# Three conditioned transformer blocks followed by a bidirectional Mamba block

A Trainium2 kernel in Tile, and a series of changes to it. Each change is traced through the code, then its result is given.

The first half runs three attention and MLP layers over eight batch items, interleaving the generators `prep`, `attend` and `post`, and stores the result to DRAM as `x_mid`. The second half is a bidirectional Mamba layer: `prep3` computes the scan inputs, `recur` runs 64 turns per direction with one scan each, and `post3` applies the output projection and gated MLP. `run_interleaved` steps the live generators in the order `recur`, `post3`, `prep3` once per turn, `paced` spreads the steps of `post3` and `prep3` over turns, and `todo` holds `recur`'s delayed `scan`, `sums` and `take` calls. In that half `tc.manual_schedule` lists the tensor, vector, scalar and gpsimd engines, so each issues its instructions in code order. Data waits are generated from tile accesses, and a tile whose tag has no free slot makes its first writer wait until an earlier tile of the tag is released.

## The inputs

The reference program's inputs, by name, type and shape:

~~~text
x: float32 [8, 512, 256]
cond_1024: float32 [8, 256]
mask_BxS_bk1: bool [8, 512]
L0_cond_Wq: float32 [256, 256]
L0_cond_bq: float32 [256]
L0_cond_Wk: float32 [256, 256]
L0_cond_bk: float32 [256]
L0_cond_Wv: float32 [256, 256]
L0_cond_bv: float32 [256]
L0_cond_Wo: float32 [256, 256]
L0_cond_bo: float32 [256]
L0_cond_Wln1: float32 [256, 512]
L0_cond_bln1: float32 [512]
L0_cond_Wln2: float32 [256, 512]
L0_cond_bln2: float32 [512]
L0_cond_W1: float32 [256, 1024]
L0_cond_b1: float32 [1024]
L0_cond_W2: float32 [1024, 256]
L0_cond_b2: float32 [256]
L1_cond_W_mod: float32 [256, 1536]
L1_cond_b_mod: float32 [1536]
L1_cond_W_qkv: float32 [256, 3072]
L1_cond_W_out: float32 [1024, 256]
L1_cond_b_out: float32 [256]
L1_cond_W1: float32 [256, 1024]
L1_cond_b1: float32 [1024]
L1_cond_W2: float32 [1024, 256]
L1_cond_b2: float32 [256]
L2_cond_qkv_w: float32 [768, 256]
L2_cond_qkv_b: float32 [768]
L2_cond_proj_w: float32 [256, 256]
L2_cond_proj_b: float32 [256]
L2_cond_fc1_w: float32 [1024, 256]
L2_cond_fc1_b: float32 [1024]
L2_cond_fc2_w: float32 [256, 1024]
L2_cond_fc2_b: float32 [256]
L2_cond_ada_w: float32 [1536, 256]
L2_cond_ada_b: float32 [1536]
L3_cond_norm1_w: float32 [256]
L3_cond_norm1_b: float32 [256]
L3_cond_norm2_w: float32 [256]
L3_cond_norm2_b: float32 [256]
L3_cond_adaln1_W: float32 [256, 768]
L3_cond_adaln1_b: float32 [768]
L3_cond_adaln2_W: float32 [256, 768]
L3_cond_adaln2_b: float32 [768]
L3_cond_in_proj_W: float32 [256, 1024]
L3_cond_conv_w: float32 [512, 1, 4]
L3_cond_conv_b: float32 [512]
L3_cond_x_proj_W: float32 [512, 80]
L3_cond_dt_proj_W: float32 [16, 512]
L3_cond_dt_proj_b: float32 [512]
L3_cond_A_log: float32 [512, 32]
L3_cond_Dp: float32 [512]
L3_cond_out_proj_W: float32 [512, 256]
L3_cond_w1: float32 [256, 384]
L3_cond_w2: float32 [256, 384]
L3_cond_w3: float32 [384, 256]
~~~

## The kernel

This version passes the check below.

~~~python
from contextlib import ExitStack
import concourse.bass as bass
import concourse.tile as tile
from concourse import mybir
from concourse._compat import with_exitstack
F32 = mybir.dt.float32
U8 = mybir.dt.uint8
AF = mybir.ActivationFunctionType
ALU = mybir.AluOpType
AX = mybir.AxisListType
PSUM = bass.MemoryType.PSUM
B, L, D = 8, 512, 256
N_STATE, D_IN, DT_RANK = 32, 512, 16
N_Q, N_G = D_IN // 32, N_STATE // 4
NEG = 1.0e9
C_ID, C_MEAN, C_EM, C_E32, C_E64 = 0, 128, 256, 384, 896
C_BASE, C_END = 256, 1408
_VECS = [
    ("bmod0", 8), ("bq0", 4), ("bk0", 4), ("bo0", 2), ("b10", 8), ("b20", 2),
    ("bmod1", 12), ("bo1", 2), ("b11", 8), ("b21", 2),
    ("bmod2", 12), ("bq2", 4), ("bk2", 4), ("bo2", 2), ("b12", 8), ("b22", 2),
    ("bmod3", 12), ("n1w", 2), ("n1b", 2), ("n2w", 2), ("n2b", 2),
    ("convw", 16), ("convb", 4), ("dtb", 4), ("Dp", 4),
]
VEC = {}
for _n, _k in _VECS:
    VEC[_n] = (sum(k for _, k in VEC.values()), _k)
N_VEC = sum(k for _, k in _VECS)
class Cfg:
    def __init__(self, layer, hd, pad, n_groups, eps, gelu, mods):
        self.layer, self.hd, self.pad, self.n_groups = layer, hd, pad, n_groups
        self.hpc = 128 // pad
        self.nh = 4 * self.hpc
        self.qscale = float(hd) ** -0.5
        self.eps, self.gelu = eps, gelu
        self.sh1, self.sc1, self.g1, self.sh2, self.sc2, self.g2 = mods
CFGS = [
    Cfg(0, 16, 32, 1, 1e-5, AF.Gelu, (2, 0, None, 6, 4, None)),
    Cfg(1, 64, 64, 2, 1e-5, AF.Gelu, (0, 2, 4, 6, 8, 10)),
    Cfg(2, 16, 32, 1, 1e-6, AF.Gelu_apprx_tanh, (0, 2, 4, 6, 8, 10)),
]
def run_interleaved(*gens):
    live = list(gens)
    while live:
        live = [g for g in live if next(g, "end") != "end"]
def paced(gen, n, first=0):
    yield from (None for _ in range(first))
    turns = 0.0
    for _ in gen:
        turns += n
        while turns >= 1.0:
            turns -= 1.0
            yield None
@with_exitstack
def dit_mamba_kernel(ctx: ExitStack, tc: tile.TileContext, t, out):
    nc = tc.nc
    cpool = ctx.enter_context(tc.tile_pool(name="cpool", bufs=1))
    base = cpool.tile([128, C_BASE], F32, tag="base", name="base")
    nc.sync.dma_start(base, t["cst"][:, 0:C_BASE])
    ident = base[:, C_ID : C_ID + 128]
    mean_w = base[:, C_MEAN : C_MEAN + 128]
    vec = cpool.tile([128, N_VEC], F32, tag="vec", name="vec")
    nc.sync.dma_start(vec, t["vec"])
    eps_t = {}
    for e in (1e-5, 1e-6):
        eps_t[e] = cpool.tile([128, 1], F32, tag=f"eps{e}", name="eps_t")
        nc.vector.memset(eps_t[e], e)
    def vcol(name, i):
        o, k = VEC[name]
        assert i < k
        return vec[:, o + i : o + i + 1]
    dram = ctx.enter_context(tc.tile_pool(name="dram", bufs=1, space=bass.MemoryType.DRAM))
    x_mid = [dram.tile([D, L], F32, tag=f"xm{b}", name="x_mid") for b in range(B)]
    modT = []
    for l, n in enumerate((8, 12, 12, 12)):
        modT.append(cpool.tile([128, n, B], F32, tag=f"mod{l}", name="modT"))
    cT = cpool.tile([128, 2, B], F32, tag="cT", name="cT")
    sT = cpool.tile([128, 2, B], F32, tag="sT", name="sT")
    sc3 = [cpool.tile([128, 2, B], F32, tag=f"sc3{i}", name="sc3") for i in range(2)]
    sh3 = [cpool.tile([128, 2, B], F32, tag=f"sh3{i}", name="sh3") for i in range(2)]
    def use_exp_ln():
        with tc.high_priority():
            tc.keep_in_program_order(nc.scalar.preload_act_table_set("natural_log_exp_and_others"))
    def layernorm(x, sc, sh, eps, hpool, tmp, ps, sq_tag="sq", fine=False):
        mu = ps()
        for k in range(2):
            nc.tensor.matmul(mu, mean_w, x[:, k, :], start=k == 0, stop=k == 1)
        if fine:
            yield None
        h = hpool.tile([128, 2, L], F32, tag="h", name="h")
        nc.vector.tensor_tensor(h, x, mu[:, None, :].to_broadcast([128, 2, L]), ALU.subtract)
        yield None
        sq = tmp.tile([128, 2, L], F32, tag=sq_tag, name="sq")
        nc.scalar.activation(sq, h, AF.Square)
        if fine:
            yield None
        var = ps()
        for k in range(2):
            nc.tensor.matmul(var, mean_w, sq[:, k, :], start=k == 0, stop=k == 1)
        yield None
        r = tmp.tile([128, L], F32, tag="rstd", name="rstd")
        nc.scalar.activation(r, var, AF.Ln, bias=eps_t[eps])
        nc.scalar.activation(r, r, AF.Exp, scale=-0.5)
        yield None
        nc.gpsimd.tensor_tensor(h, h, r[:, None, :].to_broadcast([128, 2, L]), ALU.mult)
        for k in range(2):
            nc.gpsimd.tensor_scalar(h[:, k, :], h[:, k, :], sc(k), sh(k), ALU.mult, ALU.add)
        yield h
    def col(tile_, c0, b):
        return lambda k: tile_[:, c0 + k, b : b + 1]
    with ExitStack() as actx:
        apool = actx.enter_context(tc.tile_pool(name="apool", bufs=1))
        a2 = actx.enter_context(tc.tile_pool(name="a2", bufs=2))
        ps = actx.enter_context(tc.tile_pool(name="ps", bufs=8, space=PSUM))
        def bank(name="bank"):
            return ps.tile([128, L], F32, tag="s", name=name)
        xb = [apool.tile([128, 2, L], F32, tag=f"x{b}", name="xt") for b in range(B)]
        def load_x(b):
            nc.sync.dma_start(
                xb[b], t["xT"][:, b * L : (b + 1) * L].rearrange("(k p) n -> p k n", p=128)
            )
        nc.sync.dma_start(cT, t["cT"].rearrange("(k p) n -> p k n", p=128))
        nc.scalar.activation(sT, cT, AF.Silu)
        use_exp_ln()
        def modulation(l):
            n = modT[l].shape[1]
            mp = bank()
            src = cT if l == 0 else sT
            half = n // 2
            for i in range(2):
                w = apool.tile([128, 2, half * 128], F32, tag="g", name="wmod")
                c0 = i * half * 128
                nc.scalar.dma_start(
                    w, t[f"wmod{l}"][:, c0 : c0 + half * 128].rearrange("(k p) m -> p k m", p=128)
                )
                for m in range(half):
                    o = (i * half + m) * B
                    for k in range(2):
                        nc.tensor.matmul(
                            mp[:, o : o + B], w[:, k, m * 128 : (m + 1) * 128], src[:, k, :],
                            start=k == 0, stop=k == 1,
                        )
            o = VEC[f"bmod{l}"][0]
            nc.vector.tensor_tensor(
                modT[l],
                mp[:, 0 : n * B].rearrange("p (m b) -> p m b", b=B),
                vec[:, o : o + n, None].to_broadcast([128, n, B]),
                ALU.add,
            )
            for c0 in (0, 4) if l == 0 else (2, 8):
                nc.vector.tensor_scalar(
                    modT[l][:, c0 : c0 + 2, :], modT[l][:, c0 : c0 + 2, :], 1.0, None, ALU.add
                )
        one17 = apool.tile([128, 1], F32, tag="one17", name="one17")
        nc.vector.tensor_reduce(one17, ident.rearrange("p (j d) -> p d j", d=32)[:, 17, :], AX.X, ALU.add)
        for l in (0, 2):
            o, n = VEC[f"bk{l}"]
            nc.vector.tensor_tensor(
                vec[:, o : o + n], vec[:, o : o + n], one17.to_broadcast([128, n]), ALU.add
            )
        modulation(0)
        load_x(0)
        W = {}
        def load_attn(cfg, g=0):
            l = cfg.layer
            n = 1536 if l == 1 else 1280
            w = apool.tile([128, 2, n], F32, tag="wqkv", name="wqkv")
            src = t[f"wqkv{l}"].rearrange("(k p) m -> p k m", p=128)
            for i in range(3):
                o, m = i * 512, min(512, n - i * 512)
                o_src = i * 1024 + g * 512 if l == 1 else o
                nc.sync.dma_start(w[:, :, o : o + m], src[:, :, o_src : o_src + m])
            W["qkv"] = w
            if l != 1:
                bv = apool.tile([128, D], F32, tag="bv", name="bv")
                nc.sync.dma_start(bv, t[f"bv{l}"].to_broadcast([128, D]))
                W["bv"] = bv
        def load_out(cfg):
            l = cfg.layer
            nco = 4 * cfg.n_groups
            for name, shape, tag in (
                (f"wo{l}", [128, nco, D], "wo"),
                (f"w1{l}", [128, 2, 1024], "w1"),
                (f"w2{l}", [128, 8, D], "w2"),
            ):
                w = apool.tile(shape, F32, tag=tag, name="w_" + tag)
                nc.sync.dma_start(w, t[name].rearrange("(k p) m -> p k m", p=128))
                W[tag] = w
        load_attn(CFGS[0])
        acst = apool.tile([128, C_END - C_BASE], F32, tag="acst", name="acst")
        nc.sync.dma_start(acst, t["cst"][:, C_BASE:C_END])
        def cst(col0, i, n):
            o = col0 - C_BASE + i
            return acst[:, o : o + n]
        for b in range(1, 3):
            load_x(b)
        load_out(CFGS[0])
        for b in range(3, B):
            load_x(b)
        for l in range(1, 4):
            modulation(l)
        for i, (w, bias, s0, h0) in enumerate((("n1w", "n1b", 2, 0), ("n2w", "n2b", 8, 6))):
            ow, ob = VEC[w][0], VEC[bias][0]
            bw = vec[:, ow : ow + 2, None].to_broadcast([128, 2, B])
            bb = vec[:, ob : ob + 2, None].to_broadcast([128, 2, B])
            s = modT[3][:, s0 : s0 + 2, :]
            nc.vector.tensor_tensor(sc3[i], s, bw, ALU.mult)
            nc.vector.tensor_tensor(sh3[i], s, bb, ALU.mult)
            nc.vector.tensor_tensor(sh3[i], sh3[i], modT[3][:, h0 : h0 + 2, :], ALU.add)
        vt = [apool.tile([128, 2048], F32, tag=f"vt{i}", name="vt") for i in range(2)]
        negp = [apool.tile([128, 4, 128], F32, tag=f"negp{i}", name="negp") for i in range(2)]
        for i in range(2):
            nc.gpsimd.memset(negp[i], 0.0)
        def clear_v(v):
            nc.gpsimd.memset(v, 0.0)
            nc.gpsimd.memset(v.rearrange("p (n d) -> p n d", d=32)[:, :, 16:17], 1.0)
        for i in range(2):
            clear_v(vt[i])
        class Unit:
            def __init__(self, idx, cfg, b, g):
                self.idx, self.cfg, self.b, self.g = idx, cfg, b, g
                self.first = b == 0 and g == 0
                self.last = b == B - 1 and g == cfg.n_groups - 1
        units = []
        for cfg in CFGS:
            for b in range(B):
                for g in range(cfg.n_groups):
                    units.append(Unit(len(units), cfg, b, g))
        h_of = {}
        def rows(cfg, j):
            return slice(j * cfg.pad, (j + 1) * cfg.pad)
        def prep(u):
            cfg, b, l = u.cfg, u.b, u.cfg.layer
            if l == 1 or (u.first and l > 0):
                load_attn(cfg, u.g)
            if u.g == 0:
                mod = modT[l]
                for h in layernorm(xb[b], col(mod, cfg.sc1, b), col(mod, cfg.sh1, b), cfg.eps, a2, apool, bank):
                    yield
                h_of[b] = h
            h = h_of[b]
            w = W["qkv"]
            u.qT = a2.tile([128, 4, L], F32, tag="qT", name="qT")
            u.kT = a2.tile([128, 4, L], F32, tag="kT", name="kT")
            if l == 2:
                m8 = a2.tile([128, L], U8, tag="m8", name="m8")
                nc.sync.dma_start(m8, t["mask"][:, b * L : (b + 1) * L].to_broadcast([128, L]))
                mq = apool.tile([128, L], F32, tag="mq", name="mq")
                nc.gpsimd.tensor_scalar(mq, m8, cfg.qscale, 0.0, ALU.mult, ALU.add)
                mk = apool.tile([1, L], F32, tag="mk", name="mk")
                nc.gpsimd.tensor_scalar(mk, m8[0:1, :], -1.0, NEG / cfg.qscale, ALU.add, ALU.mult)
            for c in range(4):
                pp = []
                for i in range(2):
                    p = bank()
                    pp.append(p)
                    o = i * 512 + c * 128
                    masked = l == 2 and i == 1
                    for k in range(2):
                        nc.tensor.matmul(
                            p, w[:, k, o : o + 128], h[:, k, :],
                            start=k == 0, stop=k == 1 and not masked,
                        )
                    if masked:
                        nc.tensor.matmul(p, cst(C_EM, 0, 128)[0:1, :], mk, start=False, stop=True)
                pq, pk = pp
                if l == 0:
                    nc.vector.tensor_scalar(
                        u.qT[:, c, :], pq, vcol("bq0", c), cfg.qscale, ALU.add, ALU.mult
                    )
                elif l == 1:
                    nc.vector.tensor_scalar(u.qT[:, c, :], pq, cfg.qscale, None, ALU.mult)
                else:
                    nc.vector.scalar_tensor_tensor(
                        u.qT[:, c, :], pq, vcol("bq2", c), mq, ALU.add, ALU.mult
                    )
                if l == 1:
                    nc.scalar.copy(u.kT[:, c, :], pk)
                else:
                    nc.scalar.activation(u.kT[:, c, :], pk, AF.Identity, bias=vcol(f"bk{l}", c))
                yield
            v = vt[u.idx % 2]
            if l == 2 and b < 2:
                clear_v(v)
            u.v = v.rearrange("p (t h d) -> p t h d", t=4, d=cfg.pad)
            nv = 512 if l == 1 else 256
            for half in range(2):
                for i in range(2):
                    p = bank()
                    tt = half * 2 + i
                    for k in range(2):
                        nc.tensor.matmul(
                            p[:, 0:nv], h[:, k, tt * 128 : (tt + 1) * 128], w[:, k, 1024 : 1024 + nv],
                            start=k == 0, stop=k == 1,
                        )
                    pv = p[:, 0:nv].rearrange("p (h d) -> p h d", d=cfg.hd)
                    if l == 1:
                        nc.scalar.copy(u.v[:, tt, :, :], pv)
                    else:
                        nc.vector.tensor_tensor(
                            u.v[:, tt, :, 0 : cfg.hd], pv,
                            W["bv"].rearrange("p (h d) -> p h d", d=cfg.hd), ALU.add,
                        )
                yield
        ot_of = {}
        def attend_q(u):
            cfg, nh = u.cfg, u.cfg.nh
            ot = a2.tile([128, 4, L], F32, tag="ot", name="ot", bufs=3)
            ot_of[u.b, u.g] = ot
            negm = a2.tile([128, 4, nh], F32, tag="negm", name="negm")
            sums = a2.tile([128, 4, nh], F32, tag="sums", name="sums")
            turn, weigh = [], []
            def transposes(pr):
                pt = a2.tile([128, 2, L], F32, tag="p", name="pt", bufs=4)
                for jj in range(2):
                    tp = bank("tp")
                    for kt in range(4):
                        sl = slice(kt * 128, (kt + 1) * 128)
                        nc.tensor.transpose(tp[:, sl], pr[:, jj, sl], ident)
                    nc.vector.tensor_copy(pt[:, jj, :], tp)
                return pt
            def weighted(c, j0, qt, o, pt):
                for kt in range(4):
                    for jj in range(2):
                        nc.tensor.matmul(
                            o[rows(cfg, j0 + jj), qt * 128 : (qt + 1) * 128],
                            u.v[:, kt, c * cfg.hpc + j0 + jj, :],
                            pt[:, jj, kt * 128 : (kt + 1) * 128],
                            start=kt == 0, stop=kt == 3,
                        )
                if qt == 3 and j0 + 2 == cfg.hpc:
                    nc.scalar.copy(ot[:, c, :], o)
            def advance(n_turn, n_weigh):
                while len(turn) > n_turn:
                    *at, pr = turn.pop(0)
                    weigh.append((*at, transposes(pr)))
                while len(weigh) > n_weigh:
                    weighted(*weigh.pop(0))
            for c in range(4):
                o = bank("o")
                for j0 in range(0, cfg.hpc, 2):
                    h0 = c * cfg.hpc + j0
                    for qt in range(4):
                        ss = [bank("s") for _ in range(2)]
                        for jj in range(2):
                            r = rows(cfg, j0 + jj)
                            nc.tensor.matmul(
                                ss[jj], u.qT[r, c, qt * 128 : (qt + 1) * 128], u.kT[r, c, :],
                                start=True, stop=True,
                            )
                        pr = a2.tile([128, 2, L], F32, tag="p", name="pr", bufs=4)
                        for jj in range(2):
                            h = h0 + jj
                            nm = negm[:, qt, h : h + 1]
                            nc.vector.tensor_reduce(nm, ss[jj], AX.X, ALU.max, negate=True)
                            nc.scalar.activation(
                                pr[:, jj, :], ss[jj], AF.Exp, bias=nm, accum_out=sums[:, qt, h : h + 1]
                            )
                        advance(0, 1)
                        turn.append((c, j0, qt, o, pr))
                        yield
            advance(0, 0)
            rec = a2.tile([128, 4, nh], F32, tag="rec", name="rec")
            nc.vector.reciprocal(rec, sums)
            p = bank()
            for qt in range(4):
                nc.tensor.matmul(
                    p[0:nh, qt * 128 : (qt + 1) * 128], rec[:, qt, :], ident, start=True, stop=True
                )
            recT = apool.tile([nh, L], F32, tag="y", name="recT")
            nc.vector.tensor_copy(recT, p[0:nh, :])
            yield
            for c in range(4):
                p = bank()
                nc.tensor.matmul(p, cst(C_E64, c * 128, 128)[0:nh, :], recT, start=True, stop=True)
                nc.vector.tensor_tensor(ot[:, c, :], ot[:, c, :], p, ALU.mult)
                yield
        def attend_k(u):
            cfg = u.cfg
            ot = a2.tile([128, 4, L], F32, tag="ot", name="ot", bufs=3)
            ot_of[u.b, u.g] = ot
            q2 = {}
            def largest(c, qt):
                ss = [bank("s") for _ in range(4)]
                for j in range(4):
                    r = rows(cfg, j)
                    nc.tensor.matmul(
                        ss[j], u.qT[r, c, qt * 128 : (qt + 1) * 128], u.kT[r, c, :], start=True, stop=True
                    )
                for j in range(4):
                    i = 32 * j + 17
                    nc.vector.tensor_reduce(
                        negp[c % 2][:, qt, i : i + 1], ss[j], AX.X, ALU.max, negate=True
                    )
            def extend(c):
                p = bank()
                for qt in range(4):
                    nc.tensor.transpose(p[:, qt * 128 : (qt + 1) * 128], negp[c % 2][:, qt, :], ident)
                q2[c] = a2.tile([128, L], F32, tag="q2", name="q2")
                nc.vector.tensor_tensor(q2[c], u.qT[:, c, :], p, ALU.add)
            def scores(c, kt):
                ss = [bank("st") for _ in range(4)]
                for j in range(4):
                    r = rows(cfg, j)
                    nc.tensor.matmul(
                        ss[j], u.kT[r, c, kt * 128 : (kt + 1) * 128], q2[c][r, :], start=True, stop=True
                    )
                pt = [a2.tile([128, 2, L], F32, tag="p", name="pt", bufs=4) for _ in range(2)]
                for j in range(4):
                    nc.scalar.activation(pt[j // 2][:, j % 2, :], ss[j], AF.Exp)
                return pt
            def weigh(c, kt, o, pt):
                for j in range(4):
                    nc.tensor.matmul(
                        o[rows(cfg, j), :], u.v[:, kt, c * 4 + j, :], pt[j // 2][:, j % 2, :],
                        start=kt == 0, stop=kt == 3
                    )
                if kt == 3:
                    nc.scalar.copy(ot[:, c, :], o)
            def divide(c):
                p = bank()
                for qt in range(4):
                    sl = slice(qt * 128, (qt + 1) * 128)
                    nc.tensor.transpose(p[:, sl], ot[:, c, sl], ident)
                rec = a2.tile([128, 16], F32, tag="rec", name="rec")
                nc.vector.reciprocal(rec, p.rearrange("p (n d) -> p n d", d=32)[:, :, 16])
                yield
                wide = a2.tile([128, 16, 32], F32, tag="wide", name="wide")
                nc.gpsimd.tensor_copy(wide, rec[:, :, None].to_broadcast([128, 16, 32]))
                p = bank()
                for qt in range(4):
                    nc.tensor.transpose(
                        p[:, qt * 128 : (qt + 1) * 128], wide[:, 4 * qt : 4 * qt + 4, :], ident
                    )
                nc.vector.tensor_tensor(ot[:, c, :], ot[:, c, :], p, ALU.mult)
                yield
            for qt in range(4):
                largest(0, qt)
                yield
            extend(0)
            late, dividing = None, iter(())
            for c in range(4):
                o = bank("o")
                for i in range(4):
                    pt = scores(c, i)
                    if c < 3:
                        largest(c + 1, i)
                    if late:
                        weigh(*late)
                    late = c, i, o, pt
                    next(dividing, None)
                    yield
                if c < 3:
                    extend(c + 1)
                weigh(*late)
                late = None
                dividing = divide(c)
            yield from dividing
        def attend(u):
            return attend_q(u) if u.cfg.layer == 1 else attend_k(u)
        def residual(cfg, b, m, p, bias, gate):
            x = xb[b]
            if gate is None:
                nc.vector.scalar_tensor_tensor(x[:, m, :], p, vcol(bias, m), x[:, m, :], ALU.add, ALU.add)
                return
            y = apool.tile([128, L], F32, tag="y", name="y")
            nc.scalar.activation(y, p, AF.Identity, bias=vcol(bias, m))
            nc.vector.scalar_tensor_tensor(
                x[:, m, :], y, modT[cfg.layer][:, gate + m, b : b + 1], x[:, m, :], ALU.mult, ALU.add
            )
        def post(u):
            cfg, b, l = u.cfg, u.b, u.cfg.layer
            wo, w1, w2 = W["wo"], W["w1"], W["w2"]
            nco = 4 * cfg.n_groups
            for m in range(2):
                p = bank()
                for c in range(nco):
                    nc.tensor.matmul(
                        p, wo[:, c, m * 128 : (m + 1) * 128], ot_of[b, c // 4][:, c % 4, :],
                        start=c == 0, stop=c == nco - 1,
                    )
                residual(cfg, b, m, p, f"bo{l}", cfg.g1)
            yield
            mod = modT[l]
            for h in layernorm(xb[b], col(mod, cfg.sc2, b), col(mod, cfg.sh2, b), cfg.eps, a2, apool, bank):
                yield
            p2 = [bank("p2") for _ in range(2)]
            for half in range(2):
                g = apool.tile([128, 4, L], F32, tag="g", name="g")
                for i in range(4):
                    c = half * 4 + i
                    p = bank()
                    for k in range(2):
                        nc.tensor.matmul(
                            p, w1[:, k, c * 128 : (c + 1) * 128], h[:, k, :], start=k == 0, stop=k == 1
                        )
                    nc.scalar.activation(g[:, i, :], p, cfg.gelu, bias=vcol(f"b1{l}", c))
                use_exp_ln()
                yield
                for m in range(2):
                    for c in range(4):
                        nc.tensor.matmul(
                            p2[m], w2[:, half * 4 + c, m * 128 : (m + 1) * 128], g[:, c, :],
                            start=half == 0 and c == 0, stop=half == 1 and c == 3,
                        )
                yield
            for m in range(2):
                residual(cfg, b, m, p2[m], f"b2{l}", cfg.g2)
            if l == 2:
                nc.sync.dma_start(x_mid[b].rearrange("(k p) n -> p k n", p=128), xb[b])
            if u.last and l < 2:
                load_out(CFGS[l + 1])
        run_interleaved(prep(units[0]))
        done = iter(())
        for i, u in enumerate(units):
            ahead = prep(units[i + 1]) if i + 1 < len(units) else iter(())
            run_interleaved(done, attend(u), ahead)
            done = post(u) if u.g == u.cfg.n_groups - 1 else iter(())
        run_interleaved(done)
    with ExitStack() as mctx:
        mp_ = mctx.enter_context(tc.tile_pool(name="mp", bufs=1))
        m2 = mctx.enter_context(tc.tile_pool(name="m2", bufs=2))
        mh = mctx.enter_context(tc.tile_pool(name="mh", bufs=1))
        scr = mctx.enter_context(tc.tile_pool(name="scr", bufs=2, space=bass.MemoryType.DRAM))
        ps_m = mctx.enter_context(tc.tile_pool(name="ps_m", bufs=1, space=PSUM))
        def bank():
            return ps_m.tile([128, L], F32, tag="bank", name="bank", bufs=2)
        def load(name, shape, tag):
            w = mp_.tile(shape, F32, tag=tag, name="w_" + tag)
            nc.sync.dma_start(w, t[name].rearrange("(k p) m -> p k m", p=128))
            return w
        w_in = load("w_in", [128, 2, 1024], "w_in")
        w_x = load("w_x", [128, 4, 80], "w_x")
        w_dt = mp_.tile([80, D_IN], F32, tag="w_dt", name="w_dt")
        nc.sync.dma_start(w_dt[64:80, :], t["w_dt"])
        negA = mp_.tile([128, N_Q, N_G], F32, tag="negA", name="negA")
        a_log = mh.tile([128, N_Q, N_STATE], F32, tag="e", name="a_log")
        for n in range(4):
            r = slice(32 * n, 32 * n + 32)
            nc.sync.dma_start(a_log[r, :, :], t["A_log"].rearrange("(q d) s -> d q s", d=32))
            nc.scalar.activation(
                negA[r, :, :], a_log.rearrange("p q (g n) -> p q g n", n=4)[r, :, :, n], AF.Exp
            )
        nc.vector.tensor_scalar(negA, negA, -1.0, None, ALU.mult)
        w_out = load("w_out", [128, 4, D], "w_out")
        w_g1 = load("w_g1", [128, 2, 384], "w_g1")
        w_g2 = load("w_g2", [128, 2, 384], "w_g2")
        w_g3 = load("w_g3", [128, 3, D], "w_g3")
        r32 = mp_.tile([128, 32], F32, tag="r32", name="r32")
        nc.vector.tensor_reduce(r32, ident.rearrange("p (j d) -> p d j", d=32), AX.X, ALU.add)
        r128 = mp_.tile([128, 4, 32], F32, tag="r128", name="r128")
        nc.vector.tensor_copy(r128, r32[:, None, :].to_broadcast([128, 4, 32]))
        r128 = r128.rearrange("p n d -> p (n d)")
        conv_d = mp_.tile([128, 16, 128], F32, tag="conv_d", name="conv_d")
        for i in range(16):
            nc.vector.tensor_scalar(conv_d[:, i, :], ident, vcol("convw", i), None, ALU.mult)
        dp_d = mp_.tile([128, 4, 128], F32, tag="dp_d", name="dp_d")
        for c in range(4):
            nc.vector.tensor_scalar(dp_d[:, c, :], ident, vcol("Dp", c), None, ALU.mult)
        da_t = [ps_m.tile([128, 2, L], F32, tag=f"da{i}", name="da") for i in range(2)]
        for da in da_t:
            nc.vector.memset(da[:, 1, 0:1], 0.0)
        st = {}
        def chunks(n, product, take):
            p = None
            for c in range(n + 1):
                last, p = p, product(c) if c < n else None
                if c:
                    take(c - 1, last)
                yield
        def dense(w, src, n_k):
            def product(c):
                p = bank()
                for k in range(n_k):
                    nc.tensor.matmul(
                        p, w[:, k, c * 128 : (c + 1) * 128], src[:, k, :], start=k == 0, stop=k == n_k - 1
                    )
                return p
            return product
        def prep3(b, rev):
            if not rev:
                x = mp_.tile([128, 2, L], F32, tag="x", name="x", bufs=3)
                nc.sync.dma_start(x, x_mid[b].rearrange("(k p) n -> p k n", p=128))
                st["x", b] = x
                for h in layernorm(
                    x, col(sc3[0], 0, b), col(sh3[0], 0, b), 1e-5, mh, mh, bank, "g3", fine=True
                ):
                    yield
                xp = mp_.tile([128, 4, L + 6], F32, tag="xp", name="xp")
                st["xp"] = xp
                nc.gpsimd.memset(xp[:, :, 0:3], 0.0)
                nc.gpsimd.memset(xp[:, :, L + 3 : L + 6], 0.0)
                zs = m2.tile([128, 4, L], F32, tag="zs", name="zs")
                st["zs", b] = zs
                yield from chunks(
                    8, dense(w_in, h, 2),
                    lambda c, p: nc.scalar.copy(xp[:, c, 3 : L + 3] if c < 4 else zs[:, c - 4, :], p),
                )
            xp = st["xp"]
            u = m2.tile([128, 4, L], F32, tag="u", name="u")
            def conv(c):
                p = bank()
                for k in range(4):
                    o = 6 - k if rev else k
                    nc.tensor.matmul(
                        p, conv_d[:, c * 4 + k, :], xp[:, c, o : o + L], start=k == 0, stop=k == 3
                    )
                return p
            yield from chunks(
                4, conv,
                lambda c, p: nc.scalar.activation(u[:, c, :], p, AF.Identity, bias=vcol("convb", c)),
            )
            if not rev:
                nc.scalar.activation(st["zs", b], st["zs", b], AF.Silu)
            nc.scalar.activation(u, u, AF.Silu)
            use_exp_ln()
            yield
            p = bank()
            for c in range(4):
                nc.tensor.matmul(p[0:80, :], w_x[:, c, :], u[:, c, :], start=c == 0, stop=c == 3)
            yield
            bcd = m2.tile([80, L], F32, tag="bcd", name="bcd")
            nc.scalar.copy(bcd, p[0:80, :])
            bc_s = scr.tile([64, L], F32, tag="bc", name="bc_s")
            nc.sync.dma_start(bc_s, bcd[0:64, :])
            yield
            ud, dt_s, ud_s = [], [], []
            def step(c):
                p = bank()
                nc.tensor.matmul(
                    p, w_dt[64:80, c * 128 : (c + 1) * 128], bcd[64:80, :], start=True, stop=True
                )
                return p
            p = step(0)
            yield
            for c in range(4):
                e = mh.tile([128, L], F32, tag="e", name="e")
                nc.scalar.activation(e, p, AF.Abs, bias=vcol("dtb", c))
                pos = mh.tile([128, L], F32, tag="pos", name="pos")
                nc.vector.tensor_scalar(pos, p, vcol("dtb", c), 0.0, ALU.add, ALU.max)
                nc.scalar.activation(e, e, AF.Exp, scale=-1.0)
                yield
                dt = m2.tile([128, L], F32, tag="dt", name="dt")
                nc.scalar.activation(dt, e, AF.Ln, bias=1.0)
                d = mh.tile([128, L], F32, tag="d", name="d")
                nc.vector.tensor_scalar(d, e, 1.0, -1.0, ALU.add, ALU.add)
                if c < 3:
                    p = step(c + 1)
                yield
                nc.gpsimd.tensor_tensor(d, e, d, ALU.subtract)
                nc.gpsimd.tensor_tensor(d, d, pos, ALU.add)
                nc.gpsimd.tensor_tensor(dt, dt, d, ALU.add)
                uc = m2.tile([128, L], F32, tag="ud", name="ud", bufs=8)
                nc.gpsimd.tensor_tensor(uc, u[:, c, :], dt, ALU.mult)
                ud.append(uc)
                for src, dst in ((dt, dt_s), (uc, ud_s)):
                    dst.append(scr.tile([128, L], F32, tag="du", name="du_s", bufs=16))
                    nc.sync.dma_start(dst[-1], src)
                yield
            st["in", b, rev] = u, ud, dt_s, ud_s, bc_s
        def post3(b, xs):
            x = st.pop(("x", b))
            def add(gate):
                def take(m, p):
                    nc.vector.scalar_tensor_tensor(
                        x[:, m, :], p, modT[3][:, gate + m, b : b + 1], x[:, m, :], ALU.mult, ALU.add
                    )
                return take
            yield from chunks(2, dense(w_out, xs, 4), add(4))
            for h in layernorm(
                x, col(sc3[1], 0, b), col(sh3[1], 0, b), 1e-5, mh, mh, bank, "g3", fine=True
            ):
                yield
            g = mh.tile([128, 3, L], F32, tag="g3", name="g3")
            yield from chunks(3, dense(w_g1, h, 2), lambda c, p: nc.scalar.copy(g[:, c, :], p))
            nc.scalar.activation(g, g, AF.Silu)
            use_exp_ln()
            yield
            yield from chunks(
                3, dense(w_g2, h, 2),
                lambda c, p: nc.vector.tensor_tensor(g[:, c, :], g[:, c, :], p, ALU.mult),
            )
            yield from chunks(2, dense(w_g3, g, 3), add(10))
            nc.sync.dma_start(
                out[:, b * L : (b + 1) * L].rearrange("(k p) n -> p k n", p=128), x
            )
        todo = []
        def run_due(turns):
            for i in range(len(todo)):
                todo[i][0] -= turns
            while todo and todo[0][0] <= 0:
                todo.pop(0)[1]()
        def later(turns, fn):
            todo.append([turns, fn])
            todo.sort(key=lambda e: e[0])
        def recur(b, rev, ys):
            u, ud, dt_s, ud_s, bc_s = st.pop(("in", b, rev))
            def spread(q):
                rep = []
                for name, s in (("dtr", dt_s), ("ur", ud_s)):
                    rt = mp_.tile([128, L], F32, tag=name, name=name, bufs=2 if name == "ur" else 3)
                    src = s[q // 4][32 * (q % 4) : 32 * (q % 4) + 32, :]
                    for n in range(4):
                        nc.sync.dma_start(rt[32 * n : 32 * n + 32, :], src)
                    rep.append(rt)
                return rep
            reps = [spread(0)]
            bs, cs = [], []
            src = bc_s.rearrange("(i g n) t -> i n g t", i=2, n=4)
            for gp in range(N_G // 2):
                for i, dst in ((0, bs), (1, cs)):
                    w = mp_.tile([128, 2, L], F32, tag=f"bc{i}", name="bc", bufs=4)
                    for n in range(4):
                        nc.sync.dma_start(
                            w[32 * n : 32 * n + 32, :, :],
                            src[i, n : n + 1, 2 * gp : 2 * gp + 2, :].to_broadcast([32, 2, L]),
                        )
                    dst.append(w)
            reps.append(spread(1))
            def flat(a):
                a = a.rearrange("p g t -> p (g t)")
                return a[:, ::-1] if rev else a
            n_p = N_G // 2
            n_k = N_Q * n_p
            hs, yc = {}, {}
            def rows(q):
                return slice(32 * (q % 4), 32 * (q % 4) + 32)
            def on_pool(k):
                return k % n_p == 2 and k // n_p % 4 != 3
            def inputs(k):
                q, gp = divmod(k, n_p)
                hs[k] = mp_.tile([128, 2, L], F32, tag="hs", name="hs", bufs=6)
                if on_pool(k):
                    nc.gpsimd.tensor_tensor(
                        hs[k], bs[gp], reps[q][1][:, None, :].to_broadcast([128, 2, L]), ALU.mult
                    )
                else:
                    nc.vector.tensor_tensor(hs[k], bs[gp], up[:, None, :].to_broadcast([128, 2, L]), ALU.mult)
            def scan(k):
                da = da_t[k % 2]
                nc.vector.tensor_tensor_scan(flat(hs[k]), flat(da), flat(hs[k]), 0.0, ALU.mult, ALU.add)
                if k >= n_k - 2:
                    nc.vector.memset(da[:, 1, 0:1] if rev else da[:, 0, L - 1 : L], 0.0)
                nc.gpsimd.tensor_tensor(hs[k], hs[k], cs[k % n_p], ALU.mult)
            def take(c):
                if rev:
                    nc.vector.tensor_tensor(ys[:, c, :], st["zs", b][:, c, :], yc[c], ALU.mult)
                else:
                    nc.scalar.copy(ys[:, c, :], yc[c])
            def sums(k):
                q, gp = divmod(k, n_p)
                c = q // 4
                if q % 4 == 0 and gp == 0:
                    yc[c] = ps_m.tile([128, L], F32, tag="yc", name="yc")
                    nc.tensor.matmul(yc[c], dp_d[:, c, :], u[:, c, :], start=True, stop=False)
                    if rev:
                        nc.tensor.matmul(yc[c], ident, ys[:, c, :], start=False, stop=False)
                r = rows(q)
                h = hs.pop(k)
                for i in range(2):
                    nc.tensor.matmul(
                        yc[c][r, :], r32, h[:, i, :], start=False, stop=gp == n_p - 1 and i == 1,
                        tile_position=(0, r.start),
                    )
                if q % 4 == 3 and gp == n_p - 1:
                    later(1, lambda: take(c))
            for k in range(n_k):
                q, gp = divmod(k, n_p)
                if gp == 0:
                    if q + 2 < N_Q:
                        reps.append(spread(q + 2))
                    up = ps_m.tile([128, L], F32, tag="up", name="up")
                    nc.tensor.matmul(up, r128[rows(q), :], ud[q // 4][rows(q), :], start=True, stop=True)
                da = da_t[k % 2]
                for i in range(2):
                    o = slice(1, L) if i == 1 and not rev else slice(0, L - 1) if i == 0 and rev else slice(0, L)
                    g = 2 * gp + i
                    nc.scalar.activation(da[:, i, o], reps[q][0][:, o], AF.Exp, scale=negA[:, q, g : g + 1])
                if k not in hs:
                    inputs(k)
                if k + 2 < n_k and on_pool(k + 2):
                    inputs(k + 2)
                run_due(1)
                later(1, lambda k=k: scan(k))
                later(3, lambda k=k: sums(k))
                yield
        mctx.enter_context(
            tc.manual_schedule(
                engines={nc.tensor.engine, nc.vector.engine, nc.scalar.engine, nc.gpsimd.engine}
            )
        )
        steps = [(b, rev) for b in range(B) for rev in (False, True)]
        run_interleaved(prep3(*steps[0]))
        after = iter(())
        for i, (b, rev) in enumerate(steps):
            if not rev:
                ys = mp_.tile([128, 4, L], F32, tag="ys", name="ys")
            streams = [recur(b, rev, ys), paced(after, 2, 6)]
            if i + 1 < len(steps):
                streams.append(paced(prep3(*steps[i + 1]), 2.5 if steps[i + 1][1] else 1.6))
            run_interleaved(*streams)
            after = post3(b, ys) if rev else iter(())
        while todo:
            run_due(1)
        run_interleaved(after)
def _layout(i):
    import numpy as np
    f = np.float32
    a = {k: np.asarray(v) for k, v in i.items()}
    def pad_heads(w, axis, hd=16, pad=32):
        w = np.moveaxis(w, axis, 0)
        z = np.zeros((w.shape[0] // hd, pad) + w.shape[1:], w.dtype)
        z[:, :hd] = w.reshape((-1, hd) + w.shape[1:])
        return np.moveaxis(z.reshape((-1,) + w.shape[1:]), 0, axis)
    r = {}
    r["xT"] = a["x"].reshape(B * L, D).T
    r["cT"] = a["cond_1024"].T
    r["mask"] = a["mask_BxS_bk1"].reshape(1, B * L)
    r["wmod0"] = np.concatenate([a["L0_cond_Wln1"], a["L0_cond_Wln2"]], 1)
    r["wmod1"] = a["L1_cond_W_mod"]
    r["wmod2"] = a["L2_cond_ada_w"].T
    r["wmod3"] = np.concatenate([a["L3_cond_adaln1_W"], a["L3_cond_adaln2_W"]], 1)
    r["wqkv0"] = np.concatenate(
        [pad_heads(a["L0_cond_Wq"], 1), pad_heads(a["L0_cond_Wk"], 1), a["L0_cond_Wv"]], 1
    )
    r["wqkv1"] = a["L1_cond_W_qkv"]
    q2 = a["L2_cond_qkv_w"].T
    r["wqkv2"] = np.concatenate(
        [pad_heads(q2[:, 0:256], 1), pad_heads(q2[:, 256:512], 1), q2[:, 512:768]], 1
    )
    r["bv0"] = a["L0_cond_bv"].reshape(1, D)
    r["bv2"] = a["L2_cond_qkv_b"][512:768].reshape(1, D)
    r["wo0"] = pad_heads(a["L0_cond_Wo"], 0)
    r["wo1"] = a["L1_cond_W_out"]
    r["wo2"] = pad_heads(a["L2_cond_proj_w"].T, 0)
    r["w10"], r["w20"] = a["L0_cond_W1"], a["L0_cond_W2"]
    r["w11"], r["w21"] = a["L1_cond_W1"], a["L1_cond_W2"]
    r["w12"], r["w22"] = a["L2_cond_fc1_w"].T, a["L2_cond_fc2_w"].T
    r["w_in"] = a["L3_cond_in_proj_W"]
    wx = a["L3_cond_x_proj_W"]
    r["w_x"] = np.concatenate([wx[:, DT_RANK:], wx[:, :DT_RANK]], 1)
    r["w_dt"] = a["L3_cond_dt_proj_W"]
    r["A_log"] = a["L3_cond_A_log"]
    r["w_out"] = a["L3_cond_out_proj_W"]
    r["w_g1"], r["w_g2"], r["w_g3"] = a["L3_cond_w1"], a["L3_cond_w2"], a["L3_cond_w3"]
    def head_bias(v, row=None):
        z = pad_heads(v, 0).copy()
        if row is not None:
            z.reshape(16, 32)[:, row] = 1.0
        return z
    conv = a["L3_cond_conv_w"].reshape(4, 128, 4).transpose(1, 0, 2).reshape(128, 16)
    vecs = {
        "bmod0": np.concatenate([a["L0_cond_bln1"], a["L0_cond_bln2"]]),
        "bq0": head_bias(a["L0_cond_bq"]), "bk0": head_bias(a["L0_cond_bk"]),
        "bo0": a["L0_cond_bo"], "b10": a["L0_cond_b1"], "b20": a["L0_cond_b2"],
        "bmod1": a["L1_cond_b_mod"], "bo1": a["L1_cond_b_out"],
        "b11": a["L1_cond_b1"], "b21": a["L1_cond_b2"],
        "bmod2": a["L2_cond_ada_b"],
        "bq2": head_bias(a["L2_cond_qkv_b"][0:256], 16), "bk2": head_bias(a["L2_cond_qkv_b"][256:512]),
        "bo2": a["L2_cond_proj_b"], "b12": a["L2_cond_fc1_b"], "b22": a["L2_cond_fc2_b"],
        "bmod3": np.concatenate([a["L3_cond_adaln1_b"], a["L3_cond_adaln2_b"]]),
        "n1w": a["L3_cond_norm1_w"], "n1b": a["L3_cond_norm1_b"],
        "n2w": a["L3_cond_norm2_w"], "n2b": a["L3_cond_norm2_b"],
        "convb": a["L3_cond_conv_b"], "dtb": a["L3_cond_dt_proj_b"], "Dp": a["L3_cond_Dp"],
    }
    vec = np.zeros((128, N_VEC), f)
    for name, (o, k) in VEC.items():
        vec[:, o : o + k] = conv if name == "convw" else vecs[name].reshape(k, 128).T
    r["vec"] = vec
    c = np.zeros((128, C_END), f)
    c[:, C_ID : C_ID + 128] = np.eye(128)
    c[:, C_MEAN : C_MEAN + 128] = 1.0 / D
    for j in range(4):
        c[0, C_EM + 32 * j + 16] = 1.0
        for k in range(4):
            c[4 * k + j, C_E32 + 128 * k + 32 * j : C_E32 + 128 * k + 32 * j + 32] = 1.0
            if j < 2:
                c[2 * k + j, C_E64 + 128 * k + 64 * j : C_E64 + 128 * k + 64 * j + 64] = 1.0
    r["cst"] = c
    return {k: np.ascontiguousarray(v) for k, v in r.items()}
def kernel(**inputs):
    import numpy as _np
    import concourse.bacc as _bacc
    from concourse.bass_utils import run_bass_kernel_spmd as _run
    nc = _bacc.Bacc("TRN2", target_bir_lowering=False, num_devices=1)
    laid, arrays, args = _layout(inputs), {}, {}
    for name, a in laid.items():
        arrays[f"in_{name}_dram"] = a
        args[name] = nc.dram_tensor(
            f"in_{name}_dram", a.shape, mybir.dt.from_np(a.dtype), kind="ExternalInput"
        ).ap()
    out = nc.dram_tensor("out_0_dram", (D, B * L), F32, kind="ExternalOutput").ap()
    with tile.TileContext(nc) as tc:
        dit_mamba_kernel(tc, args, out)
    r = _run(nc, [arrays], core_ids=[0])
    got = r.results[0]["out_0_dram"]
    return _np.ascontiguousarray(got.T).reshape(B, L, D)
~~~

## The check

Each version is built for the chip and then run in the instruction-level simulator with its race detector on. The run must end, and the outputs must be finite and agree with the reference within bounds. A version can fail by a data race (a PSUM bank conflict among them), a semaphore race, a deadlock, NaN or inf, wrong values, a read of memory that it has not written, or a refusal by the build. The simulator fills memory that was never written with NaN and refuses most reads of bytes that still belong to an earlier tile. Tile gives a tile its slot at its first write; tiles of one tag take their slots in the order in which the code first writes them, while other ready work may be reordered; a deadlock over slots is found when the kernel is built.

## Change 1, to the kernel above

~~~diff
--- before.py
+++ after.py
@@ -727,9 +727,12 @@
                 return slice(32 * (q % 4), 32 * (q % 4) + 32)
             def on_pool(k):
                 return k % n_p == 2 and k // n_p % 4 != 3
+            def widen(q):
+                up[q] = ps_m.tile([128, L], F32, tag="up", name="up", bufs=2)
+                nc.tensor.matmul(up[q], r128[rows(q), :], ud[q // 4][rows(q), :], start=True, stop=True)
             def inputs(k):
                 q, gp = divmod(k, n_p)
-                hs[k] = mp_.tile([128, 2, L], F32, tag="hs", name="hs", bufs=6)
+                hs[k] = mp_.tile([128, 2, L], F32, tag="hs", name="hs", bufs=7)
                 if on_pool(k):
                     nc.gpsimd.tensor_tensor(
                         hs[k], bs[gp], reps[q][1][:, None, :].to_broadcast([128, 2, L]), ALU.mult
~~~

The change defines a function `widen` in `recur`, which stores tiles into `up` by index, and raises the slots of tag `hs` from 6 to 7. Two things are to be checked: whether every use of `up` that is executed agrees with the kind of object `up` is at that point, and whether the pools open in the second half fit in SBUF with seven `hs` slots.

No printed line calls `widen`. The loop over `k` still executes `up = ps_m.tile([128, L], F32, tag="up", name="up")` at `gp == 0`, and `inputs` still reads `up[:, None, :]`, so `up` is one tile at every executed use. PSUM stays at two `bank` slots, two banks each for `da0` and `da1`, one `yc` and one `up`: eight. This place holds.

One `hs` slot is 2 × 512 × 4 = 4096 bytes per partition, so seven take 28672. In `mp` the weights and constants take 36224 bytes, `x` 12288, `xp` 8288, `dtr` and `ur` 10240, `bc0` and `bc1` 32768 and `ys` 8192; with `hs` that is 136672. `m2` takes 57344, and `cpool`, still open, 3424. The sum is 197440.

The Trainium skill's page "SBUF — State Buffer" gives about 208 KiB usable, or 212992 bytes, so roughly 15 KiB remain for `mh`, the last SBUF pool opened. `mh` needs 4096 for `h`, 6144 for `g3` and 2048 each for `rstd`, `e`, `pos` and `d`: 18432 bytes, or 18 KiB. The pool cannot be placed.

Verdict: the build refuses it.

Result: the version was refused by the build.

~~~text
ValueError: Not enough space for pool "mh" with 18 kb per partition, max_allocated=0 in MemoryType.SB. There was 15.03125 kb per partition left
  Pool allocated at kernel.py:523
  line 897, in kernel: dit_mamba_kernel(tc, args, out)
~~~

## Change 2, to the kernel above

~~~diff
--- before.py
+++ after.py
@@ -592,27 +592,28 @@
                 nc.gpsimd.memset(xp[:, :, L + 3 : L + 6], 0.0)
                 zs = m2.tile([128, 4, L], F32, tag="zs", name="zs")
                 st["zs", b] = zs
-                yield from chunks(
-                    8, dense(w_in, h, 2),
-                    lambda c, p: nc.scalar.copy(xp[:, c, 3 : L + 3] if c < 4 else zs[:, c - 4, :], p),
-                )
+                for c in range(8):
+                    p = bank()
+                    for k in range(2):
+                        nc.tensor.matmul(
+                            p, w_in[:, k, c * 128 : (c + 1) * 128], h[:, k, :], start=k == 0, stop=k == 1
+                        )
+                    nc.scalar.copy(xp[:, c, 3 : L + 3] if c < 4 else zs[:, c - 4, :], p)
+                    yield
             xp = st["xp"]
             u = m2.tile([128, 4, L], F32, tag="u", name="u")
-            def conv(c):
+            for c in range(4):
                 p = bank()
                 for k in range(4):
                     o = 6 - k if rev else k
                     nc.tensor.matmul(
                         p, conv_d[:, c * 4 + k, :], xp[:, c, o : o + L], start=k == 0, stop=k == 3
                     )
-                return p
-            yield from chunks(
-                4, conv,
-                lambda c, p: nc.scalar.activation(u[:, c, :], p, AF.Identity, bias=vcol("convb", c)),
-            )
+                nc.scalar.activation(u[:, c, :], p, AF.Identity, bias=vcol("convb", c))
+                yield
             if not rev:
                 nc.scalar.activation(st["zs", b], st["zs", b], AF.Silu)
-            nc.scalar.activation(u, u, AF.Silu)
+            tc.keep_in_program_order(nc.scalar.activation(u, u, AF.Silu))
             use_exp_ln()
             yield
             p = bank()
~~~

The change replaces `chunks` in `prep3` with loops that evacuate each `bank` tile in the turn that fills it, and wraps the Silu of `u` in `tc.keep_in_program_order`. Two things are to be checked: whether the pinned Silu keeps a satisfiable order with the conv evacuations and `use_exp_ln`, and whether two `bank` slots still serve `prep3` and `post3` under the fixed engine order.

`tc.manual_schedule` lists the scalar engine, so the four conv evacuations into `u`, the Silu of `u` and the preload in `use_exp_ln` are issued in code order. Pinning the Silu, by the call's name, asks for that order again: after every earlier preload and before the next one. All these edges run from an earlier line to a later one, so the order is satisfiable.

Beside `recur(b, True)`, `prep3` is alone with one unread tile at a time. Beside `recur(b, False)` it steps every 2.5 turns: conv tiles are read in their own turns, 0, 2, 5 and 7, the `w_x` product is held over turns 12–15, and the `w_dt` products over 17–20, 22–27, 30–35 and 37–42. `post3` steps at turns 6, 8, 10 and on, and its `chunks` issue a product just before reading the previous one.

Three tiles meet only at turns 26 and 38. There the new matmul waits for the `take` issued directly after it, `nc.scalar.copy` at 26 and `nc.vector.tensor_tensor` at 38, and what precedes that `take` on its engine needs no later tensor work. Two slots suffice.

Verdict: it passes the check.

Result: the version passed the check.

## Change 3, to the kernel above

~~~diff
--- before.py
+++ after.py
@@ -562,11 +562,10 @@
             nc.vector.memset(da[:, 1, 0:1], 0.0)
         st = {}
         def chunks(n, product, take):
-            p = None
-            for c in range(n + 1):
-                last, p = p, product(c) if c < n else None
-                if c:
-                    take(c - 1, last)
+            for c in range(n):
+                p = product(c)
+                yield
+                take(c, p)
                 yield
         def dense(w, src, n_k):
             def product(c):
~~~

The change rewrites `chunks` so that each product is followed by a yield, then its `take`, then another yield, with no product issued ahead. Two things are to be checked: whether `prep3` and `post3`, each holding a `bank` tile across a yield, can always obtain one of the two slots, and whether the longer generators keep their reads of `ys` and `u` correctly ordered against `recur`'s queued work.

`recur` takes no `bank` tile; only `prep3` and `post3` do. In the new `chunks`, `take(c, p)` is issued before `product(c + 1)`. `layernorm` reads `mu` before it fills `var`, the copy to `bcd` reads the `w_x` product before `step(0)`, and `step(c + 1)` follows the writes of `e` and `pos` that read the old `p`. Each generator therefore has at most one unread tile, two in all for two slots. A `bank` matmul waits only for reads issued earlier in the code, so no circle can form.

`post3` now yields 27 times at two turns each from turn 6, and its `w_out` products read `ys` at turns 6 and 10. The preceding `recur` leaves `sums(63)` and `take(3)` for turns 2 and 3, ahead of both, and the next `ys` tile is first written at turn 19.

Forward `prep3` yields 46 times at 1.6, past the 64 turns, and `run_interleaved` finishes it before the next `recur` starts. The calls left in `todo` do not touch `u`: its last reader, the `dp_d` matmul in `sums(48)`, was issued at turn 51.

Verdict: it passes the check.

Result: the version passed the check.

## Change 4, to the kernel above

~~~diff
--- before.py
+++ after.py
@@ -660,27 +660,48 @@
             st["in", b, rev] = u, ud, dt_s, ud_s, bc_s
         def post3(b, xs):
             x = st.pop(("x", b))
-            def add(gate):
-                def take(m, p):
-                    nc.vector.scalar_tensor_tensor(
-                        x[:, m, :], p, modT[3][:, gate + m, b : b + 1], x[:, m, :], ALU.mult, ALU.add
-                    )
-                return take
-            yield from chunks(2, dense(w_out, xs, 4), add(4))
-            for h in layernorm(
-                x, col(sc3[1], 0, b), col(sh3[1], 0, b), 1e-5, mh, mh, bank, "g3", fine=True
-            ):
+            for m in range(2):
+                p = bank()
+                for c in range(4):
+                    nc.tensor.matmul(
+                        p, w_out[:, c, m * 128 : (m + 1) * 128], xs[:, c, :], start=c == 0, stop=c == 3
+                    )
+                nc.vector.scalar_tensor_tensor(
+                    x[:, m, :], p, modT[3][:, 4 + m, b : b + 1], x[:, m, :], ALU.mult, ALU.add
+                )
+                yield
+            for h in layernorm(x, col(sc3[1], 0, b), col(sh3[1], 0, b), 1e-5, mh, mh, bank, "g3"):
                 yield
             g = mh.tile([128, 3, L], F32, tag="g3", name="g3")
-            yield from chunks(3, dense(w_g1, h, 2), lambda c, p: nc.scalar.copy(g[:, c, :], p))
+            for c in range(3):
+                p = bank()
+                for k in range(2):
+                    nc.tensor.matmul(
+                        p, w_g1[:, k, c * 128 : (c + 1) * 128], h[:, k, :], start=k == 0, stop=k == 1
+                    )
+                nc.scalar.copy(g[:, c, :], p)
+                yield
             nc.scalar.activation(g, g, AF.Silu)
             use_exp_ln()
             yield
-            yield from chunks(
-                3, dense(w_g2, h, 2),
-                lambda c, p: nc.vector.tensor_tensor(g[:, c, :], g[:, c, :], p, ALU.mult),
-            )
-            yield from chunks(2, dense(w_g3, g, 3), add(10))
+            for c in range(3):
+                p = bank()
+                for k in range(2):
+                    nc.tensor.matmul(
+                        p, w_g2[:, k, c * 128 : (c + 1) * 128], h[:, k, :], start=k == 0, stop=k == 1
+                    )
+                nc.vector.tensor_tensor(g[:, c, :], g[:, c, :], p, ALU.mult)
+                yield
+            for m in range(2):
+                p = bank()
+                for c in range(3):
+                    nc.tensor.matmul(
+                        p, w_g3[:, c, m * 128 : (m + 1) * 128], g[:, c, :], start=c == 0, stop=c == 2
+                    )
+                nc.vector.scalar_tensor_tensor(
+                    x[:, m, :], p, modT[3][:, 10 + m, b : b + 1], x[:, m, :], ALU.mult, ALU.add
+                )
+                yield
             nc.sync.dma_start(
                 out[:, b * L : (b + 1) * L].rearrange("(k p) n -> p k n", p=128), x
             )
~~~

The change writes out `post3`'s four `chunks` calls as loops that read each `bank` tile in the turn that fills it, and calls `layernorm` without `fine`. Two things are to be checked: whether the loops keep the weight slices, accumulation flags and gate columns of the calls they replace, and whether the two `bank` slots and single `g3` slot are released in time under the fixed engine order.

`dense` multiplies `w[:, k, c * 128 : (c + 1) * 128]` by `src[:, k, :]`, starting at the first `k` and stopping at the last. The new loops run 2, 3, 3 and 2 output chunks, as the calls did. `w_out` stops at `c == 3`, `w_g1` and `w_g2` at `k == 1`, and `w_g3` at `c == 2`, with the same slices. The gates `4 + m` and `10 + m` are those of `add(4)` and `add(10)`. The arithmetic is unchanged.

`post3` steps at turns 6, 8, 10 and on; only `var` crosses a yield, from turn 12 to 14. Reverse `prep3`, at 2.5 turns per step, has two conv tiles open at once only within turns 2, 5 and 7, reads its last at 10 and fills the `w_x` tile at 15. At turn 7 the read of `post3`'s turn-6 tile is already issued. At most two tiles are unread, so each `bank` matmul waits only on earlier code.

In tag `g3`, `sq` is written and read by `var`'s matmuls at turn 12, and `g` is first written at 18. Reverse `prep3` runs no `layernorm`; the next `sq` belongs to the following forward `prep3`, after `g`'s last reader at turn 34.

Verdict: it passes the check.

Result: the version passed the check.
